# A change to a kernel

A Trainium2 kernel in raw Bass. Each change is traced through the code before it is run; then its result is given, and at the end why.

## The inputs

From the reference program:

~~~python
kernel_name = 'mk_dlrm_tower_d1_rec_r8_4de1dd'
~~~

The reference program's inputs, by name, type and shape:

~~~text
dense_ctx: float32 [1024, 16]
ids: int32 [1024, 39]
tbl_0: float32 [1000, 16]
tbl_1: float32 [125000, 16]
tbl_2: float32 [12500, 16]
tbl_3: float32 [12500, 16]
tbl_4: float32 [125000, 16]
tbl_5: float32 [1250, 16]
tbl_6: float32 [1000, 16]
tbl_7: float32 [12500, 16]
tbl_8: float32 [12500, 16]
tbl_9: float32 [125000, 16]
tbl_10: float32 [125000, 16]
tbl_11: float32 [12500, 16]
tbl_12: float32 [1000, 16]
tbl_13: float32 [1250, 16]
tbl_14: float32 [1000, 16]
tbl_15: float32 [125000, 16]
tbl_16: float32 [125000, 16]
tbl_17: float32 [1250, 16]
tbl_18: float32 [12500, 16]
tbl_19: float32 [12500, 16]
tbl_20: float32 [1250, 16]
tbl_21: float32 [1250, 16]
tbl_22: float32 [1250, 16]
tbl_23: float32 [12500, 16]
tbl_24: float32 [1250, 16]
tbl_25: float32 [125000, 16]
tbl_26: float32 [125000, 16]
tbl_27: float32 [125000, 16]
tbl_28: float32 [12500, 16]
tbl_29: float32 [1250, 16]
tbl_30: float32 [12500, 16]
tbl_31: float32 [125000, 16]
tbl_32: float32 [1000, 16]
tbl_33: float32 [1000, 16]
tbl_34: float32 [1250, 16]
tbl_35: float32 [12500, 16]
tbl_36: float32 [125000, 16]
tbl_37: float32 [125000, 16]
tbl_38: float32 [1000, 16]
W_top1: float32 [272, 512]
b_top1: float32 [512]
W_top2: float32 [512, 256]
b_top2: float32 [256]
W_top3: float32 [256, 1]
L0_rec_W0: float32 [128, 1521]
L0_rec_W1: float32 [128, 4992]
~~~

## The kernel

This version passes the check below.

~~~python
from contextlib import ExitStack
import concourse.bass as bass
from concourse import mybir
F32 = mybir.dt.float32
BF16 = mybir.dt.bfloat16
I32 = mybir.dt.int32
ALU = mybir.AluOpType
ACT = mybir.ActivationFunctionType
P = 128
FIELDS = 39
WIDTH = 16
BATCH = 1024
TILES = BATCH // P
CHUNKS = 4
CB = P // CHUNKS
COLS = WIDTH * CB
BLOCKS = 4
BB = CB // BLOCKS
PARTS = 3
R = 3
GROUPS = 7
PAIRS = R * FIELDS
GROUP_ROWS = [PAIRS] * 6 + [2 * FIELDS]
LEFTS, RIGHTS = 2, 4
ITEMS = LEFTS + RIGHTS
SUM_ORDER = [(0, 0), (0, 4), (1, 1), (1, 5), (2, 2), (2, 6), (3, 3)]
PF = PARTS * FIELDS
J = FIELDS + 1
H = 128
HID1, HID2 = 512, 256
M1, M2 = HID1 // P, HID2 // P
HALF = WIDTH // 2
SMALL = 16
SP = 125
DEPTHS = (8, 10)
BATCHES = ((0, 4), (4, 10), (10, 16))
HOTS = 4
HALF_SMALL = SMALL // 2
C_PICK = 0
C_SPREAD = C_PICK + ITEMS * PAIRS
C_IDENT = C_SPREAD + J
C_MASK = C_IDENT + P
C_ROWS = C_MASK + BB
C_ALL = C_ROWS + sum(DEPTHS)
def build(nc, ids, ids_small, tables, consts, w0a, w0b, w1, dense, wt1, wtd, b1, wt2, b2, wt3, out):
    depth = [t.shape[0] // SP for t in tables[0:SMALL]]
    first_slot = [sum(depth[0:f]) for f in range(SMALL + 1)]
    slots = first_slot[SMALL]
    rows_at = [sum(DEPTHS[0:DEPTHS.index(d)]) for d in depth]
    with ExitStack() as ctx:
        def sb(name, shape, dt=F32):
            return ctx.enter_context(nc.sbuf_tensor(name, shape, dt))
        def pb(name):
            return ctx.enter_context(nc.psum_tensor(name, [P, 512], F32))
        def sem(name):
            return ctx.enter_context(nc.semaphore(name))
        ids_sb = sb("ids_sb", [P, TILES, FIELDS], I32)
        rows_now = sb("rows_now", [P, 2, FIELDS], I32)
        consts_sb = sb("consts_sb", [P, C_ALL])
        consts_bf = sb("consts_bf", [P, C_MASK], BF16)
        emb = sb("emb", [P, 2, FIELDS, WIDTH])
        rest = sb("rest", [P, FIELDS, WIDTH])
        parts = sb("parts", [P, PARTS, FIELDS, WIDTH], BF16)
        cols = sb("cols", [P, P, WIDTH], BF16)
        left = sb("left", [P, LEFTS, COLS])
        pairs = sb("pairs", [P, 2, GROUPS, COLS])
        w0 = sb("w0", [P, GROUPS, H])
        w0_other = sb("w0_other", [P, GROUPS, H])
        w1_sb = sb("w1_sb", [P, FIELDS, H])
        spread_e = sb("spread_e", [P, 2, BLOCKS, J, BB])
        x1_sb = sb("x1_sb", [P, BLOCKS, H])
        gram = sb("gram", [P, J, P])
        z2_sb = sb("z2_sb", [P, P])
        dense_sb = sb("dense_sb", [WIDTH, BATCH])
        wtd_sb = sb("wtd_sb", [WIDTH, HID1])
        dense_part = sb("dense_part", [P, M1, BATCH])
        wt1_sb = sb("wt1_sb", [P, 2, HID1])
        b1_sb = sb("b1_sb", [P, M1])
        wt2_sb = sb("wt2_sb", [P, M1, HID2])
        b2_sb = sb("b2_sb", [P, M2])
        wt3_sb = sb("wt3_sb", [P, M2])
        hid1_sum = sb("hid1_sum", [P, M1, P])
        hid1 = sb("hid1", [P, M1, P])
        hid2 = sb("hid2", [P, M2, P])
        y_sb = sb("y_sb", [1, BATCH])
        F16 = mybir.dt.float16
        gram_flat = gram[:].rearrange("p j b -> p (j b)")
        small_tab = gram_flat[:, 0:slots * WIDTH].rearrange("p (m d) -> p m d", d=WIDTH)
        small_rest = gram_flat[:, slots * WIDTH:2 * slots * WIDTH].rearrange("p (m d) -> p m d", d=WIDTH)
        pairs_flat = pairs[:].rearrange("p u g n -> p (u g n)")
        small_words = slots * PARTS * WIDTH // 2
        small_parts = pairs_flat[:, 0:small_words].bitcast(BF16).rearrange("p (m a d) -> p m a d", a=PARTS, d=WIDTH)
        ids_words = SMALL * P // 2
        ids_f16 = pairs_flat[:, small_words:small_words + ids_words].bitcast(F16).rearrange("p (f b) -> p f b", b=P)
        ids_rep = pairs_flat[:, small_words + ids_words:small_words + 3 * ids_words].bitcast(I32)
        spread_flat = spread_e[:].rearrange("p u q j b -> p (u q j b)")
        rows_words = sum(DEPTHS) * P // 2
        row_numbers = spread_flat[:, 0:rows_words].bitcast(F16).rearrange("p (m b) -> p m b", b=P)
        hot = sb("hot", [P, HOTS, max(DEPTHS), P], BF16)
        pick_ps = [pb("pick_ps0"), pb("pick_ps1")]
        x1_ps = [pb("x1_ps0"), pb("x1_ps1")]
        gram_ps = [pb("gram_ps0"), pb("gram_ps1")]
        spread_ps = pb("spread_ps")
        misc_ps = pb("misc_ps")
        ids_loaded = sem("ids_loaded")
        consts_loaded = sem("consts_loaded")
        ids_rep_loaded = sem("ids_rep_loaded")
        small_loaded = [sem(f"small_loaded{n}") for n in range(len(BATCHES))]
        small_step = sem("small_step")
        small_rested = sem("small_rested")
        hot_done = sem("hot_done")
        hot_used = sem("hot_used")
        small_copied = sem("small_copied")
        dense_loaded = sem("dense_loaded")
        w0_loaded = sem("w0_loaded")
        w1_loaded = sem("w1_loaded")
        mlp_loaded = sem("mlp_loaded")
        constants_ready = sem("constants_ready")
        w0_ready = sem("w0_ready")
        dense_done = sem("dense_done")
        dense_copied = sem("dense_copied")
        rows_ready = sem("rows_ready")
        rows_seen = sem("rows_seen")
        gathered = [sem("gathered0"), sem("gathered1")]
        emb_read = sem("emb_read")
        split_step = sem("split_step")
        split_done = sem("split_done")
        turned = sem("turned")
        cols_copied = sem("cols_copied")
        cols_copied_2 = sem("cols_copied_2")
        picked = sem("picked")
        left_copied = sem("left_copied")
        pairs_done = sem("pairs_done")
        spread_done = sem("spread_done")
        diag_done = sem("diag_done")
        x1_done = sem("x1_done")
        x1_copied = sem("x1_copied")
        gram_done = sem("gram_done")
        gram_copied = sem("gram_copied")
        z2_done = sem("z2_done")
        z2_copied = sem("z2_copied")
        hid1_done = sem("hid1_done")
        hid1_added = sem("hid1_added")
        hid1_ready = sem("hid1_ready")
        hid2_done = sem("hid2_done")
        hid2_ready = sem("hid2_ready")
        score_done = sem("score_done")
        score_copied = sem("score_copied")
        stored = sem("stored")
        block = ctx.enter_context(nc.Block())
        def turned_view(bank):
            return bank[0:PF, :].bitcast(BF16).rearrange("p (d b) -> p b d", b=P)
        @block.sync
        def _(sp):
            sp.dma_start(ids_sb[:], ids).then_inc(ids_loaded, 16)
            sp.dma_start(ids_rep, ids_small.to_broadcast([P, SMALL * P])).then_inc(ids_rep_loaded, 16)
            sp.dma_start(consts_sb[:], consts).then_inc(consts_loaded, 16)
            for n, (lo, hi) in enumerate(BATCHES):
                for f in range(lo, hi):
                    sp.dma_start(small_tab[0:SP, first_slot[f]:first_slot[f + 1], :],
                                 tables[f].rearrange("(p m) d -> p m d", p=SP)).then_inc(small_loaded[n], 16)
                if n == 0:
                    for dst, src in ((dense_sb[:], dense), (wtd_sb[:], wtd), (b1_sb[:], b1)):
                        sp.dma_start(dst, src).then_inc(dense_loaded, 16)
            for dst, src in ((w0[0:PAIRS], w0a), (w0_other[0:PAIRS], w0b)):
                sp.dma_start(dst, src).then_inc(w0_loaded, 16)
            sp.dma_start(w1_sb[:], w1).then_inc(w1_loaded, 16)
            for dst, src in ((wt1_sb[:], wt1), (wt2_sb[:], wt2), (b2_sb[:], b2), (wt3_sb[:], wt3)):
                sp.dma_start(dst, src).then_inc(mlp_loaded, 16)
            sp.wait_ge(score_copied, TILES)
            sp.dma_start(out, y_sb[:]).then_inc(stored, 16)
            sp.wait_ge(stored, 16)
        @block.gpsimd
        def _(pool):
            def gather(k, parity, fields=range(FIELDS)):
                nc.gpsimd.tensor_copy(rows_now[:, parity:parity + 1, :], ids_sb[:, bass.ds(k, 1), :]
                                      ).then_inc(rows_ready, 1)
                pool.wait_ge(rows_ready, k + 1)
                pool.sem_inc(rows_seen, 1)
                for f in fields:
                    pool.indirect_dma_start(
                        out=emb[:, parity, f, :], out_offset=None, in_=tables[f],
                        in_offset=bass.IndirectOffsetOnAxis(ap=rows_now[:, parity, f:f + 1], axis=0),
                    ).then_inc(gathered[parity], 16)
            pool.wait_ge(ids_loaded, 16)
            gather(0, 0, range(SMALL, FIELDS))
            gather(1, 1)
            with pool.Fori(1, TILES // 2) as pair:
                k = 2 * pair
                pool.wait_ge(emb_read, k - 1)
                gather(k, 0)
                pool.wait_ge(emb_read, k)
                gather(k + 1, 1)
        @block.scalar
        def _(act):
            def small_batch_part(n, a):
                lo, hi = (first_slot[f] for f in BATCHES[n])
                if a == 0:
                    act.wait_ge(small_loaded[n], 16 * (BATCHES[n][1] - BATCHES[n][0]))
                else:
                    act.wait_ge(small_rested, 2 * n + 1)
                src = (small_tab, small_rest)[a]
                nc.scalar.copy(small_parts[0:SP, lo:hi, a, :], src[0:SP, lo:hi, :]).then_inc(small_step, 1)
            def copy_small(bank):
                act.wait_ge(hot_used, HALF_SMALL * (bank + 1))
                f = HALF_SMALL * bank
                nc.scalar.copy(parts[:, :, f:f + HALF_SMALL, :],
                               gram_ps[bank][:, 0:HALF_SMALL * PARTS * WIDTH].rearrange(
                                   "p (f a d) -> p a f d", a=PARTS, d=WIDTH)).then_inc(small_copied, 1)
            def copy_dense(steps):
                act.wait_ge(dense_loaded, 48)
                for n in steps:
                    m, half = n // 2, n % 2
                    act.wait_ge(dense_done, n + 1)
                    nc.scalar.activation(dense_part[:, m, half * 512:half * 512 + 512], x1_ps[n % 2][:],
                                         ACT.Identity, bias=b1_sb[:, m:m + 1]).then_inc(dense_copied, 1)
            def copy_cols(k):
                act.wait_ge(turned, 2 * k + 1)
                nc.scalar.copy(cols[0:PF, :, 0:HALF], turned_view(spread_ps)).then_inc(cols_copied, 1)
            def copy_left(c, first=False):
                for a in range(LEFTS):
                    act.wait_ge(picked, ITEMS * c + a + 1)
                    if a == 0 and not first:
                        act.wait_ge(pairs_done, RIGHTS * c)
                    nc.scalar.copy(left[0:PAIRS, a, :], pick_ps[a][0:PAIRS]).then_inc(left_copied, 1)
            def copy_x1(c, first=False):
                act.wait_ge(x1_done, c + 1)
                if not first:
                    act.wait_ge(gram_done, BLOCKS * c)
                return c
            def copy_x1_of(bank, c, first=False):
                copy_x1(c, first)
                nc.scalar.copy(x1_sb[:], x1_ps[bank][:].rearrange("p (q i) -> p q i", i=H)
                               ).then_inc(x1_copied, 1)
            def copy_gram(k, s, q):
                act.wait_ge(gram_done, BLOCKS * (CHUNKS * k + s) + q + 1)
                b = s * CB + q * BB
                nc.scalar.copy(gram[:, :, b:b + BB],
                               gram_ps[q % 2][:, 0:J * BB].rearrange("p (j b) -> p j b", b=BB)
                               ).then_inc(gram_copied, 1)
            def copy_z2(k):
                act.wait_ge(z2_done, k + 1)
                nc.scalar.copy(z2_sb[:], misc_ps[:, 0:P]).then_inc(z2_copied, 1)
            def relu_hid2(k, first=False):
                act.wait_ge(hid2_done, k + 1)
                if not first:
                    act.wait_ge(score_done, k)
                for m in range(M2):
                    nc.scalar.activation(hid2[:, m, :], misc_ps[:, m * P:(m + 1) * P], ACT.Relu,
                                         bias=b2_sb[:, m:m + 1]).then_inc(hid2_ready, 1)
            def copy_score(k):
                act.wait_ge(score_done, k + 1)
                nc.scalar.copy(y_sb[:, bass.ds(k * P, P)], misc_ps[0:1, 0:P]).then_inc(score_copied, 1)
            def tile(k, first=False, second=False, last=False):
                for s in range(CHUNKS):
                    c = CHUNKS * k + s
                    grams = not (first and s == 0)
                    gk, gs = (k - 1, CHUNKS - 1) if s == 0 else (k, s - 1)
                    if grams:
                        copy_x1_of(gs % 2, c - 1, first=first and s == 1)
                    if s == 1 and not first:
                        act.wait_ge(hid1_done, k)
                    if s < 3:
                        copy_left(c + 1)
                        for q in range(BLOCKS) if grams else ():
                            copy_gram(gk, gs, q)
                            if s == 2 and q == 2 and not first:
                                relu_hid2(k - 1, first=second)
                        if s == 0 and not first:
                            copy_z2(k - 1)
                    elif last:
                        for q in range(BLOCKS):
                            copy_gram(gk, gs, q)
                    else:
                        copy_cols(k + 1)
                        copy_gram(gk, gs, 0)
                        copy_left(c + 1)
                        copy_gram(gk, gs, 1)
                        copy_gram(gk, gs, 2)
                        copy_gram(gk, gs, 3)
                    if s == 3 and not first:
                        copy_score(k - 1)
            act.wait_ge(ids_rep_loaded, 16)
            nc.scalar.copy(ids_f16, ids_rep.rearrange("p (f b) -> p f b", b=P)).then_inc(small_step, 1)
            act.wait_ge(consts_loaded, 16)
            nc.scalar.copy(row_numbers, consts_sb[:, C_ROWS:C_ALL, None].to_broadcast([P, sum(DEPTHS), P])
                           ).then_inc(small_step, 1)
            small_batch_part(0, 0)
            small_batch_part(0, 1)
            copy_dense(range(0, 2))
            small_batch_part(1, 0)
            copy_dense(range(2, 4))
            small_batch_part(1, 1)
            small_batch_part(2, 0)
            copy_dense(range(4, 6))
            small_batch_part(2, 1)
            copy_dense(range(6, 8))
            copy_small(0)
            copy_small(1)
            act.wait_ge(constants_ready, 3)
            copy_cols(0)
            copy_left(0, first=True)
            act.wait_ge(mlp_loaded, 64)
            tile(0, first=True)
            tile(1, second=True)
            with act.Fori(2, TILES - 1) as k:
                tile(k)
            tile(TILES - 1, last=True)
            end = TILES - 1
            copy_x1_of((CHUNKS - 1) % 2, CHUNKS * TILES - 1)
            for q in range(BLOCKS):
                copy_gram(end, CHUNKS - 1, q)
            copy_z2(end)
            relu_hid2(end)
            copy_score(end)
        @block.vector
        def _(dve):
            def split(k, parity, first=False):
                at = SMALL if first else 0
                e, rest_e = emb[:, parity, at:, :], rest[:, at:, :]
                part = [parts[:, a, at:, :] for a in range(PARTS)]
                dve.wait_ge(gathered[parity], 8 * FIELDS * (k + 2 - parity) - (16 * SMALL if parity == 0 else 0))
                if not first:
                    dve.wait_ge(turned, 2 * k)
                nc.vector.tensor_copy(part[0], e).then_inc(split_step, 1)
                dve.wait_ge(split_step, 2 * k + 1)
                nc.vector.tensor_tensor(rest_e, e, part[0], ALU.subtract).then_inc(emb_read, 1)
                dve.wait_ge(emb_read, k + 1)
                nc.vector.tensor_copy(part[1], rest_e).then_inc(split_step, 1)
                dve.wait_ge(split_step, 2 * k + 2)
                nc.vector.tensor_tensor(part[2], rest_e, part[1], ALU.subtract).then_inc(split_done, 1)
            def small_rests(n, step):
                lo, hi = (first_slot[f] for f in BATCHES[n])
                rest_n, tab_n = small_rest[0:SP, lo:hi, :], small_tab[0:SP, lo:hi, :]
                part = [small_parts[0:SP, lo:hi, a, :] for a in range(PARTS)]
                dve.wait_ge(small_step, 2 + 2 * n + step + 1)
                if step == 0:
                    dve.wait_ge(small_loaded[n], 16 * (BATCHES[n][1] - BATCHES[n][0]))
                    nc.vector.tensor_tensor(rest_n, tab_n, part[0], ALU.subtract).then_inc(small_rested, 1)
                else:
                    nc.vector.tensor_tensor(part[2], rest_n, part[1], ALU.subtract).then_inc(small_rested, 1)
            def one_hot(f):
                if f >= HOTS:
                    dve.wait_ge(hot_used, f - HOTS + 1)
                nc.vector.tensor_tensor(hot[0:SP, f % HOTS, 0:depth[f], :],
                                        ids_f16[0:SP, f:f + 1, :].to_broadcast([SP, depth[f], P]),
                                        row_numbers[0:SP, rows_at[f]:rows_at[f] + depth[f], :],
                                        ALU.is_equal).then_inc(hot_done, 1)
            def copy_cols(k):
                dve.wait_ge(turned, 2 * k + 2)
                nc.vector.tensor_copy(cols[0:PF, :, HALF:WIDTH], turned_view(misc_ps)).then_inc(cols_copied_2, 1)
            def multiply(c, buf, b):
                dve.wait_ge(picked, ITEMS * c + LEFTS + b + 1)
                n = len(range(b, GROUPS, RIGHTS))
                nc.vector.tensor_tensor(pairs[0:PAIRS, buf, b:GROUPS:RIGHTS, :],
                                        pick_ps[b % 2][0:PAIRS, None, :].to_broadcast([PAIRS, n, COLS]),
                                        left[0:PAIRS, 0:n, :], ALU.mult).then_inc(pairs_done, 1)
            def diagonal(c, buf, first=False):
                dve.wait_ge(spread_done, c + 1)
                if not first:
                    dve.wait_ge(gram_done, BLOCKS * (c - 1))
                e = spread_ps[:, 0:BLOCKS * J].rearrange("p (q j) -> p q j", j=J)
                nc.vector.tensor_tensor(
                    spread_e[:, buf], e[:, :, :, None].to_broadcast([P, BLOCKS, J, BB]),
                    consts_sb[:, None, None, C_MASK:C_ROWS].to_broadcast([P, BLOCKS, J, BB]),
                    ALU.mult).then_inc(diag_done, 1)
            def hidden1(k, first=False):
                dve.wait_ge(hid1_done, k + 1)
                nc.vector.tensor_tensor(hid1_sum[:], misc_ps[:].rearrange("p (m b) -> p m b", b=P),
                                        dense_part[:, :, bass.ds(k * P, P)], ALU.add).then_inc(hid1_added, 1)
                dve.wait_ge(hid1_added, k + 1)
                if not first:
                    dve.wait_ge(hid2_done, k)
                nc.vector.tensor_scalar(hid1[:], hid1_sum[:], 0.0, None, ALU.max).then_inc(hid1_ready, 1)
            def chunk(c, buf, early=False, between=None):
                if not early:
                    dve.wait_ge(x1_done, c - 1)
                dve.wait_ge(left_copied, LEFTS * (c + 1))
                for b in range(RIGHTS):
                    multiply(c, buf, b)
                    if b == 0 and between is not None:
                        between()
            def tile(k, parity, first=False, second=False, last=False):
                for s in range(CHUNKS):
                    if s == 3 and last:
                        break
                    if s == 3:
                        copy_cols(k + 1)
                    mlp = None
                    if s == 1 and not first:
                        def mlp():
                            hidden1(k - 1, first=second)
                    chunk(CHUNKS * k + s + 1, (s + 1) % 2, early=first and s == 0, between=mlp)
                    diagonal(CHUNKS * k + s + 1, (s + 1) % 2, first=first and s == 0)
                    if s == (2 if first or second else 1) and not last:
                        split(k + 1, 1 - parity)
            dve.wait_ge(consts_loaded, 16)
            nc.vector.tensor_copy(consts_bf[:], consts_sb[:, 0:C_MASK]).then_inc(constants_ready, 1)
            nc.vector.memset(cols[96:P], 1.0).then_inc(constants_ready, 2)
            for n, (lo, hi) in enumerate(BATCHES):
                small_rests(n, 0)
                for f in range(lo, lo + 2):
                    one_hot(f)
                small_rests(n, 1)
                for f in range(lo + 2, hi):
                    one_hot(f)
            dve.wait_ge(w0_loaded, 32)
            nc.vector.tensor_tensor(w0[0:PAIRS], w0[0:PAIRS], w0_other[0:PAIRS], ALU.add).then_inc(w0_ready, 1)
            split(0, 0, first=True)
            dve.wait_ge(small_copied, 2)
            copy_cols(0)
            chunk(0, 0, early=True)
            diagonal(0, 0, first=True)
            tile(0, 0, first=True)
            dve.wait_ge(dense_copied, 2 * M1)
            tile(1, 1, second=True)
            with dve.Fori(1, TILES // 2 - 1) as pair:
                k = 2 * pair
                tile(k, 0)
                tile(k + 1, 1)
            tile(TILES - 2, 0)
            tile(TILES - 1, 1, last=True)
            hidden1(TILES - 1)
        @block.tensor
        def _(pe):
            def small_field(f):
                batch = next(n for n, (lo, hi) in enumerate(BATCHES) if lo <= f < hi)
                if f == BATCHES[batch][0]:
                    pe.wait_ge(small_rested, 2 * batch + 2)
                pe.wait_ge(hot_done, f + 1)
                at = f % HALF_SMALL * PARTS * WIDTH
                for m in range(depth[f]):
                    mm = nc.tensor.matmul(gram_ps[f // HALF_SMALL][:, at:at + PARTS * WIDTH],
                                          hot[0:SP, f % HOTS, m, :],
                                          small_parts[0:SP, first_slot[f] + m, :, :].rearrange("p a d -> p (a d)"),
                                          start=(m == 0), stop=(m == depth[f] - 1))
                mm.then_inc(hot_used, 1)
            def dense_products(steps):
                pe.wait_ge(dense_loaded, 48)
                for n in steps:
                    m, half = n // 2, n % 2
                    if n >= 2:
                        pe.wait_ge(dense_copied, n - 1)
                    nc.tensor.matmul(x1_ps[n % 2][:], wtd_sb[:, m * P:(m + 1) * P],
                                     dense_sb[:, half * 512:half * 512 + 512],
                                     start=True, stop=True).then_inc(dense_done, 1)
            def turn(k, half, first=False, used=None):
                if half == 0:
                    pe.wait_ge(split_done, k + 1)
                    if not first:
                        pe.wait_ge(diag_done, CHUNKS * k)
                elif used is not None:
                    pe.wait_ge(hid2_ready, M2 * used)
                out_ps = (spread_ps, misc_ps)[half][0:PF, :].bitcast(BF16)
                for n in range(HALF):
                    mm = nc.tensor.transpose(out_ps[:, n * P:(n + 1) * P],
                                             parts[:, :, :, half * HALF + n].rearrange("p a f -> p (a f)"),
                                             consts_bf[:, C_IDENT:C_IDENT + P])
                mm.then_inc(turned, 1)
            def spread(s, c, first=False):
                if not first:
                    pe.wait_ge(diag_done, c)
                for q in range(BLOCKS):
                    b = s * CB + q * BB
                    mm = nc.tensor.matmul(spread_ps[:, q * J:(q + 1) * J], cols[0:PF + 1, b:b + BB, :].rearrange("p b d -> p (b d)"),
                                          consts_bf[0:PF + 1, C_SPREAD:C_SPREAD + J], start=True, stop=True)
                mm.then_inc(spread_done, 1)
            def pick(k, s, c, m, first=False):
                if m == 0 and s == 0:
                    pe.wait_ge(cols_copied, k + 1)
                    pe.wait_ge(cols_copied_2, k + 1)
                if m < LEFTS:
                    if not first:
                        pe.wait_ge(pairs_done, RIGHTS * c + m - 1)
                elif m < 2 * LEFTS:
                    pe.wait_ge(left_copied, LEFTS * c + m - 1)
                else:
                    pe.wait_ge(pairs_done, RIGHTS * c + m - 3)
                at = C_PICK + m * PAIRS
                nc.tensor.matmul(pick_ps[m % 2][0:PAIRS, :], consts_bf[0:PF, at:at + PAIRS],
                                 cols[0:PF, s * CB:(s + 1) * CB, :], start=True, stop=True).then_inc(picked, 1)
            def sum_pairs(c, buf, step, early=False):
                b, g = SUM_ORDER[step]
                if g < RIGHTS:
                    pe.wait_ge(pairs_done, RIGHTS * c + b + 1)
                if step == 0 and not early:
                    pe.wait_ge(x1_copied, c - 1)
                n = GROUP_ROWS[g]
                for q in range(BLOCKS):
                    mm = nc.tensor.matmul(x1_ps[buf][:, q * H:(q + 1) * H],
                                          pairs[0:n, buf, g, q * P:(q + 1) * P], w0[0:n, g, :],
                                          start=(step == 0 and q == 0), stop=(step == GROUPS - 1),
                                          skip_group_check=True)
                if step == GROUPS - 1:
                    mm.then_inc(x1_done, 1)
            def gram_block(c, buf, q, early=False):
                if q == 0:
                    pe.wait_ge(x1_copied, c + 1)
                    pe.wait_ge(diag_done, c + 1)
                if not (early and q < 2):
                    pe.wait_ge(gram_copied, BLOCKS * c + q - 1)
                nc.tensor.matmul(gram_ps[q % 2][:, 0:J * BB], x1_sb[:, q, :],
                                 spread_e[:, buf, q].rearrange("p j b -> p (j b)"),
                                 start=True, stop=True).then_inc(gram_done, 1)
            def second_layer(k, first=False):
                if not first:
                    pe.wait_ge(score_copied, k)
                pe.wait_ge(gram_copied, CHUNKS * BLOCKS * (k + 1))
                for j in range(FIELDS):
                    mm = nc.tensor.matmul(misc_ps[:, 0:P], w1_sb[:, j, :], gram[:, j, :],
                                          start=(j == 0), stop=(j == FIELDS - 1))
                mm.then_inc(z2_done, 1)
            def mlp1(k):
                pe.wait_ge(z2_copied, k + 1)
                for m in range(M1):
                    at = misc_ps[:, m * P:(m + 1) * P]
                    nc.tensor.matmul(at, wt1_sb[:, 0, m * P:(m + 1) * P], gram[:, FIELDS, :], start=True, stop=False)
                    mm = nc.tensor.matmul(at, wt1_sb[:, 1, m * P:(m + 1) * P], z2_sb[:], start=False, stop=True)
                mm.then_inc(hid1_done, 1)
            def mlp2(k):
                pe.wait_ge(hid1_ready, k + 1)
                for m in range(M2):
                    for n in range(M1):
                        mm = nc.tensor.matmul(misc_ps[:, m * P:(m + 1) * P], wt2_sb[:, n, m * P:(m + 1) * P],
                                              hid1[:, n, :], start=(n == 0), stop=(n == M1 - 1))
                mm.then_inc(hid2_done, 1)
            def mlp3(k):
                pe.wait_ge(hid2_ready, M2 * (k + 1))
                for n in range(M2):
                    mm = nc.tensor.matmul(misc_ps[0:1, 0:P], wt3_sb[:, n:n + 1], hid2[:, n, :],
                                          start=(n == 0), stop=(n == M2 - 1))
                mm.then_inc(score_done, 1)
            early_picks = {0: (0, 1), 1: (2, 3), 2: (4,), 3: (5,)}
            late_picks = {2: (0, 1), 3: (2, 3), 4: (4,), 5: (5,)}
            picks = [early_picks] * (CHUNKS - 1) + [late_picks]
            def tile(k, first=False, second=False, last=False):
                for s in range(CHUNKS):
                    c = CHUNKS * k + s
                    buf, nbuf = s % 2, (s + 1) % 2
                    nk, ns = (k + 1, 0) if s == CHUNKS - 1 else (k, s + 1)
                    grams = not (first and s == 0)
                    prepare = not (last and s == CHUNKS - 1)
                    for g in range(GROUPS):
                        sum_pairs(c, buf, g, early=first and s < 2)
                        if s == CHUNKS - 1 and prepare and g < 2:
                            turn(nk, g, used=None if first else k)
                        if grams and 1 <= g <= BLOCKS:
                            gram_block(c - 1, nbuf, g - 1, early=first and s == 1)
                        if prepare and g in picks[s]:
                            for m in picks[s][g]:
                                pick(nk, ns, c + 1, m)
                        if prepare and g == 3:
                            spread(ns, c + 1)
                        if not first:
                            if s == 1 and g == 0:
                                mlp1(k - 1)
                            if s == 2 and g == 2:
                                mlp2(k - 1)
                            if s == 3 and g == 4:
                                mlp3(k - 1)
                    if not first and s == 0:
                        second_layer(k - 1, first=second)
            dense_products(range(0, 4))
            for f in range(0, 10):
                small_field(f)
            dense_products(range(4, 8))
            for f in range(10, SMALL):
                small_field(f)
            pe.wait_ge(small_copied, 2)
            pe.wait_ge(constants_ready, 3)
            pe.wait_ge(dense_copied, 2 * M1)
            turn(0, 0, first=True)
            turn(0, 1)
            for m in range(ITEMS):
                pick(0, 0, 0, m, first=True)
            spread(0, 0, first=True)
            pe.wait_ge(w0_ready, 1)
            tile(0, first=True)
            pe.wait_ge(w1_loaded, 16)
            pe.wait_ge(mlp_loaded, 64)
            tile(1, second=True)
            with pe.Fori(2, TILES - 1) as k:
                tile(k)
            tile(TILES - 1, last=True)
            end = TILES - 1
            for q in range(BLOCKS):
                gram_block(CHUNKS * TILES - 1, (CHUNKS - 1) % 2, q)
            second_layer(end)
            mlp1(end)
            mlp2(end)
            mlp3(end)
def constants():
    import numpy as np
    c = np.zeros((P, C_ALL), np.float32)
    for part in range(PARTS):
        for r in range(R):
            for k in range(FIELDS):
                at = C_PICK + r * FIELDS + k
                for a in range(LEFTS):
                    c[part * FIELDS + (k - r - R * RIGHTS * a) % FIELDS, at + a * PAIRS] = 1
                for b in range(RIGHTS):
                    c[part * FIELDS + (k + R * b) % FIELDS, at + (LEFTS + b) * PAIRS] = 1
        for j in range(FIELDS):
            c[part * FIELDS + j, C_SPREAD + j] = 1
    c[PF, C_SPREAD + FIELDS] = 1
    c[:, C_IDENT:C_IDENT + P] = np.eye(P)
    for p in range(P):
        c[p, C_MASK + p // WIDTH] = 1
    at = C_ROWS
    for depth in DEPTHS:
        c[0:SP, at:at + depth] = np.arange(SP * depth).reshape(SP, depth)
        at += depth
    return c
def pair_fields():
    import numpy as np
    r = np.arange(PAIRS) // FIELDS
    k = np.arange(PAIRS) % FIELDS
    g = np.arange(GROUPS)[:, None]
    return (k - r - R * RIGHTS * (g // RIGHTS)) % FIELDS, (k + R * (g % RIGHTS)) % FIELDS
def kernel(**inputs):
    import numpy as np
    import concourse.bacc as bacc
    from concourse.bass_utils import run_bass_kernel_spmd
    x = {n: np.asarray(a) for n, a in inputs.items()}
    order = sorted(range(FIELDS), key=lambda f: x[f"tbl_{f}"].shape[0])
    lf, rt = pair_fields()
    used = np.arange(PAIRS)[None, :] < np.array(GROUP_ROWS)[:, None]
    w = x["L0_rec_W0"].reshape(H, FIELDS, FIELDS)[:, order][:, :, order]
    ids = x["ids"][:, order]
    w0a = np.where(used[:, :, None], w[:, lf, rt].transpose(1, 2, 0), np.float32(0)).transpose(1, 0, 2)
    w0b = np.where((used & (lf != rt))[:, :, None], w[:, rt, lf].transpose(1, 2, 0), np.float32(0)).transpose(1, 0, 2)
    arrays = {
        "ids": ids.reshape(TILES, P, FIELDS).transpose(1, 0, 2),
        "ids_small": ids[0:P, 0:SMALL].T.reshape(1, SMALL * P),
        **{f"tbl_{f}": x[f"tbl_{f}"] for f in range(FIELDS)},
        "consts": constants(),
        "w0a": w0a,
        "w0b": w0b,
        "w1": x["L0_rec_W1"].reshape(H, H, FIELDS)[:, :, order].transpose(1, 2, 0),
        "dense": x["dense_ctx"].T,
        "wt1": x["W_top1"][0:2 * H].reshape(2, H, HID1).transpose(1, 0, 2),
        "wtd": x["W_top1"][2 * H:],
        "b1": x["b_top1"].reshape(M1, P).T,
        "wt2": x["W_top2"].reshape(M1, P, HID2).transpose(1, 0, 2),
        "b2": x["b_top2"].reshape(M2, P).T,
        "wt3": x["W_top3"].reshape(M2, P).T,
    }
    nc = bacc.Bacc("TRN2", target_bir_lowering=False, num_devices=1)
    aps = {}
    for name, a in arrays.items():
        arrays[name] = np.ascontiguousarray(a)
        aps[name] = nc.dram_tensor(f"{name}_dram", a.shape, mybir.dt.from_np(a.dtype), kind="ExternalInput").ap()
    out = nc.dram_tensor("y_dram", (1, BATCH), F32, kind="ExternalOutput").ap()
    build(nc, aps["ids"], aps["ids_small"], [aps[f"tbl_{f}"] for f in order],
          *[aps[n] for n in ("consts", "w0a", "w0b", "w1", "dense", "wt1", "wtd", "b1", "wt2", "b2", "wt3")], out)
    r = run_bass_kernel_spmd(nc, [{f"{n}_dram": a for n, a in arrays.items()}], core_ids=[0])
    return r.results[0]["y_dram"].reshape(BATCH, 1)
~~~

## The check

Each version is built for the chip and then run in the instruction-level simulator with its race detector on. The run must end, and the outputs must be finite and agree with the reference within bounds. A version can fail by a data race, a semaphore race, a deadlock, NaN or inf, wrong values, a read of memory that it has not written, or a refusal by the build. The simulator fills memory that was never written with NaN and refuses most reads of bytes that still belong to an earlier tile.

## Change 1, to the kernel above

~~~diff
--- before.py
+++ after.py
@@ -17,13 +17,11 @@
 BLOCKS = 4
 BB = CB // BLOCKS
 PARTS = 3
-R = 3
-GROUPS = 7
-PAIRS = R * FIELDS
-GROUP_ROWS = [PAIRS] * 6 + [2 * FIELDS]
-LEFTS, RIGHTS = 2, 4
-ITEMS = LEFTS + RIGHTS
-SUM_ORDER = [(0, 0), (0, 4), (1, 1), (1, 5), (2, 2), (2, 6), (3, 3)]
+ITEMS = 4
+LEFTS = 3
+MEMBERS = [(0, 0), (0, 1), (0, 2), (1, 2), (0, 3), (1, 3), (2, 3)]
+GROUPS = len(MEMBERS)
+FIRST_GROUP = [[right for _, right in MEMBERS].index(m) for m in range(ITEMS)]
 PF = PARTS * FIELDS
 J = FIELDS + 1
 H = 128
@@ -37,7 +35,7 @@
 HOTS = 4
 HALF_SMALL = SMALL // 2
 C_PICK = 0
-C_SPREAD = C_PICK + ITEMS * PAIRS
+C_SPREAD = C_PICK + ITEMS * P
 C_IDENT = C_SPREAD + J
 C_MASK = C_IDENT + P
 C_ROWS = C_MASK + BB
@@ -162,7 +160,7 @@
                 if n == 0:
                     for dst, src in ((dense_sb[:], dense), (wtd_sb[:], wtd), (b1_sb[:], b1)):
                         sp.dma_start(dst, src).then_inc(dense_loaded, 16)
-            for dst, src in ((w0[0:PAIRS], w0a), (w0_other[0:PAIRS], w0b)):
+            for dst, src in ((w0[:], w0a), (w0_other[:], w0b)):
                 sp.dma_start(dst, src).then_inc(w0_loaded, 16)
             sp.dma_start(w1_sb[:], w1).then_inc(w1_loaded, 16)
             for dst, src in ((wt1_sb[:], wt1), (wt2_sb[:], wt2), (b2_sb[:], b2), (wt3_sb[:], wt3)):
@@ -217,12 +215,12 @@
             def copy_cols(k):
                 act.wait_ge(turned, 2 * k + 1)
                 nc.scalar.copy(cols[0:PF, :, 0:HALF], turned_view(spread_ps)).then_inc(cols_copied, 1)
-            def copy_left(c, first=False):
-                for a in range(LEFTS):
+            def copy_left(c, which, first=False):
+                for a in which:
                     act.wait_ge(picked, ITEMS * c + a + 1)
                     if a == 0 and not first:
-                        act.wait_ge(pairs_done, RIGHTS * c)
-                    nc.scalar.copy(left[0:PAIRS, a, :], pick_ps[a][0:PAIRS]).then_inc(left_copied, 1)
+                        act.wait_ge(pairs_done, ITEMS * c)
+                    nc.scalar.copy(left[:, a, :], pick_ps[a % 2][:]).then_inc(left_copied, 1)
             def copy_x1(c, first=False):
                 act.wait_ge(x1_done, c + 1)
                 if not first:
@@ -261,9 +259,12 @@
                     if s == 1 and not first:
                         act.wait_ge(hid1_done, k)
                     if s < 3:
-                        copy_left(c + 1)
-                        for q in range(BLOCKS) if grams else ():
-                            copy_gram(gk, gs, q)
+                        copy_left(c + 1, (0, 1))
+                        for q in range(BLOCKS):
+                            if q == 2:
+                                copy_left(c + 1, (2,))
+                            if grams:
+                                copy_gram(gk, gs, q)
                             if s == 2 and q == 2 and not first:
                                 relu_hid2(k - 1, first=second)
                         if s == 0 and not first:
@@ -274,10 +275,10 @@
                     else:
                         copy_cols(k + 1)
                         copy_gram(gk, gs, 0)
-                        copy_left(c + 1)
-                        copy_gram(gk, gs, 1)
-                        copy_gram(gk, gs, 2)
-                        copy_gram(gk, gs, 3)
+                        copy_left(c + 1, (0, 1))
+                        for q in range(1, BLOCKS):
+                            copy_gram(gk, gs, q)
+                        copy_left(c + 1, (2,))
                     if s == 3 and not first:
                         copy_score(k - 1)
             act.wait_ge(ids_rep_loaded, 16)
@@ -292,14 +293,13 @@
             copy_dense(range(2, 4))
             small_batch_part(1, 1)
             small_batch_part(2, 0)
-            copy_dense(range(4, 6))
             small_batch_part(2, 1)
-            copy_dense(range(6, 8))
+            copy_dense(range(4, 8))
             copy_small(0)
             copy_small(1)
             act.wait_ge(constants_ready, 3)
             copy_cols(0)
-            copy_left(0, first=True)
+            copy_left(0, range(LEFTS), first=True)
             act.wait_ge(mlp_loaded, 64)
             tile(0, first=True)
             tile(1, second=True)
@@ -349,12 +349,14 @@
             def copy_cols(k):
                 dve.wait_ge(turned, 2 * k + 2)
                 nc.vector.tensor_copy(cols[0:PF, :, HALF:WIDTH], turned_view(misc_ps)).then_inc(cols_copied_2, 1)
-            def multiply(c, buf, b):
-                dve.wait_ge(picked, ITEMS * c + LEFTS + b + 1)
-                n = len(range(b, GROUPS, RIGHTS))
-                nc.vector.tensor_tensor(pairs[0:PAIRS, buf, b:GROUPS:RIGHTS, :],
-                                        pick_ps[b % 2][0:PAIRS, None, :].to_broadcast([PAIRS, n, COLS]),
-                                        left[0:PAIRS, 0:n, :], ALU.mult).then_inc(pairs_done, 1)
+            def multiply(c, buf, m):
+                dve.wait_ge(picked, ITEMS * c + m + 1)
+                dve.wait_ge(left_copied, LEFTS * c + min(m + 1, LEFTS))
+                n = max(m, 1)
+                at = FIRST_GROUP[m]
+                nc.vector.tensor_tensor(pairs[:, buf, at:at + n, :],
+                                        pick_ps[m % 2][:, None, :].to_broadcast([P, n, COLS]),
+                                        left[:, 0:n, :], ALU.mult).then_inc(pairs_done, 1)
             def diagonal(c, buf, first=False):
                 dve.wait_ge(spread_done, c + 1)
                 if not first:
@@ -375,10 +377,9 @@
             def chunk(c, buf, early=False, between=None):
                 if not early:
                     dve.wait_ge(x1_done, c - 1)
-                dve.wait_ge(left_copied, LEFTS * (c + 1))
-                for b in range(RIGHTS):
-                    multiply(c, buf, b)
-                    if b == 0 and between is not None:
+                for m in range(ITEMS):
+                    multiply(c, buf, m)
+                    if m == 1 and between is not None:
                         between()
             def tile(k, parity, first=False, second=False, last=False):
                 for s in range(CHUNKS):
@@ -394,9 +395,9 @@
                     diagonal(CHUNKS * k + s + 1, (s + 1) % 2, first=first and s == 0)
                     if s == (2 if first or second else 1) and not last:
                         split(k + 1, 1 - parity)
+            nc.vector.memset(cols[96:P], 1.0).then_inc(constants_ready, 2)
             dve.wait_ge(consts_loaded, 16)
             nc.vector.tensor_copy(consts_bf[:], consts_sb[:, 0:C_MASK]).then_inc(constants_ready, 1)
-            nc.vector.memset(cols[96:P], 1.0).then_inc(constants_ready, 2)
             for n, (lo, hi) in enumerate(BATCHES):
                 small_rests(n, 0)
                 for f in range(lo, lo + 2):
@@ -404,9 +405,9 @@
                 small_rests(n, 1)
                 for f in range(lo + 2, hi):
                     one_hot(f)
+            split(0, 0, first=True)
             dve.wait_ge(w0_loaded, 32)
-            nc.vector.tensor_tensor(w0[0:PAIRS], w0[0:PAIRS], w0_other[0:PAIRS], ALU.add).then_inc(w0_ready, 1)
-            split(0, 0, first=True)
+            nc.vector.tensor_tensor(w0[:], w0[:], w0_other[:], ALU.add).then_inc(w0_ready, 1)
             dve.wait_ge(small_copied, 2)
             copy_cols(0)
             chunk(0, 0, early=True)
@@ -469,29 +470,24 @@
                 if m == 0 and s == 0:
                     pe.wait_ge(cols_copied, k + 1)
                     pe.wait_ge(cols_copied_2, k + 1)
-                if m < LEFTS:
-                    if not first:
-                        pe.wait_ge(pairs_done, RIGHTS * c + m - 1)
-                elif m < 2 * LEFTS:
-                    pe.wait_ge(left_copied, LEFTS * c + m - 1)
-                else:
-                    pe.wait_ge(pairs_done, RIGHTS * c + m - 3)
-                at = C_PICK + m * PAIRS
-                nc.tensor.matmul(pick_ps[m % 2][0:PAIRS, :], consts_bf[0:PF, at:at + PAIRS],
+                if m < 2 and not first:
+                    pe.wait_ge(pairs_done, ITEMS * c + m - 1)
+                elif m >= 2:
+                    pe.wait_ge(pairs_done, ITEMS * c + m - 1)
+                at = C_PICK + m * P
+                nc.tensor.matmul(pick_ps[m % 2][:], consts_bf[0:PF, at:at + P],
                                  cols[0:PF, s * CB:(s + 1) * CB, :], start=True, stop=True).then_inc(picked, 1)
-            def sum_pairs(c, buf, step, early=False):
-                b, g = SUM_ORDER[step]
-                if g < RIGHTS:
-                    pe.wait_ge(pairs_done, RIGHTS * c + b + 1)
-                if step == 0 and not early:
+            def sum_pairs(c, buf, g, early=False):
+                if g in FIRST_GROUP:
+                    pe.wait_ge(pairs_done, ITEMS * c + FIRST_GROUP.index(g) + 1)
+                if g == 0 and not early:
                     pe.wait_ge(x1_copied, c - 1)
-                n = GROUP_ROWS[g]
                 for q in range(BLOCKS):
                     mm = nc.tensor.matmul(x1_ps[buf][:, q * H:(q + 1) * H],
-                                          pairs[0:n, buf, g, q * P:(q + 1) * P], w0[0:n, g, :],
-                                          start=(step == 0 and q == 0), stop=(step == GROUPS - 1),
+                                          pairs[:, buf, g, q * P:(q + 1) * P], w0[:, g, :],
+                                          start=(g == 0 and q == 0), stop=(g == GROUPS - 1),
                                           skip_group_check=True)
-                if step == GROUPS - 1:
+                if g == GROUPS - 1:
                     mm.then_inc(x1_done, 1)
             def gram_block(c, buf, q, early=False):
                 if q == 0:
@@ -530,8 +526,8 @@
                     mm = nc.tensor.matmul(misc_ps[0:1, 0:P], wt3_sb[:, n:n + 1], hid2[:, n, :],
                                           start=(n == 0), stop=(n == M2 - 1))
                 mm.then_inc(score_done, 1)
-            early_picks = {0: (0, 1), 1: (2, 3), 2: (4,), 3: (5,)}
-            late_picks = {2: (0, 1), 3: (2, 3), 4: (4,), 5: (5,)}
+            early_picks = {0: (0, 1), 2: (2,), 3: (3,)}
+            late_picks = {2: (0, 1), 4: (2,), 5: (3,)}
             picks = [early_picks] * (CHUNKS - 1) + [late_picks]
             def tile(k, first=False, second=False, last=False):
                 for s in range(CHUNKS):
@@ -563,9 +559,9 @@
             dense_products(range(0, 4))
             for f in range(0, 10):
                 small_field(f)
-            dense_products(range(4, 8))
             for f in range(10, SMALL):
                 small_field(f)
+            dense_products(range(4, 8))
             pe.wait_ge(small_copied, 2)
             pe.wait_ge(constants_ready, 3)
             pe.wait_ge(dense_copied, 2 * M1)
@@ -589,17 +585,28 @@
             mlp1(end)
             mlp2(end)
             mlp3(end)
+def quads():
+    n = FIELDS - 3
+    u = [n, n + 1, n + 2]
+    sets = []
+    for t in range(n):
+        sets.append((t, (t + 2) % n, (t + 10) % n, (t + 17) % n))
+        sets.append((t, (t + 3) % n, (t + 14) % n, (t + 23) % n))
+        sets.append((u[t % 3], t, (t + 1) % n, (t + 5) % n))
+    for t in range(6):
+        for six in ((0, 6, 12, 18), (0, 6, 24, 30), (12, 18, 24, 30)):
+            sets.append(tuple(t + x for x in six))
+    sets.append((u[0], u[1], u[2], 0))
+    sets.append(sets[0])
+    assert len(sets) == P
+    return sets
 def constants():
     import numpy as np
     c = np.zeros((P, C_ALL), np.float32)
     for part in range(PARTS):
-        for r in range(R):
-            for k in range(FIELDS):
-                at = C_PICK + r * FIELDS + k
-                for a in range(LEFTS):
-                    c[part * FIELDS + (k - r - R * RIGHTS * a) % FIELDS, at + a * PAIRS] = 1
-                for b in range(RIGHTS):
-                    c[part * FIELDS + (k + R * b) % FIELDS, at + (LEFTS + b) * PAIRS] = 1
+        for row, fields in enumerate(quads()):
+            for m, f in enumerate(fields):
+                c[part * FIELDS + f, C_PICK + m * P + row] = 1
         for j in range(FIELDS):
             c[part * FIELDS + j, C_SPREAD + j] = 1
     c[PF, C_SPREAD + FIELDS] = 1
@@ -613,18 +620,26 @@
     return c
 def pair_fields():
     import numpy as np
-    r = np.arange(PAIRS) // FIELDS
-    k = np.arange(PAIRS) % FIELDS
-    g = np.arange(GROUPS)[:, None]
-    return (k - r - R * RIGHTS * (g // RIGHTS)) % FIELDS, (k + R * (g % RIGHTS)) % FIELDS
+    q = np.array(quads())
+    left = np.stack([q[:, a] for a, _ in MEMBERS])
+    right = np.stack([q[:, b] for _, b in MEMBERS])
+    used = np.zeros(left.shape, bool)
+    seen = set()
+    for g, (a, b) in enumerate(MEMBERS):
+        for row in range(P):
+            pair = frozenset((left[g, row], right[g, row]))
+            if (len(pair) == 1) == (a == b) and pair not in seen:
+                used[g, row] = True
+                seen.add(pair)
+    assert len(seen) == FIELDS * (FIELDS + 1) // 2
+    return left, right, used
 def kernel(**inputs):
     import numpy as np
     import concourse.bacc as bacc
     from concourse.bass_utils import run_bass_kernel_spmd
     x = {n: np.asarray(a) for n, a in inputs.items()}
     order = sorted(range(FIELDS), key=lambda f: x[f"tbl_{f}"].shape[0])
-    lf, rt = pair_fields()
-    used = np.arange(PAIRS)[None, :] < np.array(GROUP_ROWS)[:, None]
+    lf, rt, used = pair_fields()
     w = x["L0_rec_W0"].reshape(H, FIELDS, FIELDS)[:, order][:, :, order]
     ids = x["ids"][:, order]
     w0a = np.where(used[:, :, None], w[:, lf, rt].transpose(1, 2, 0), np.float32(0)).transpose(1, 0, 2)
~~~

### Trace

1. The diff, hunk by hunk.
- Constants: ITEMS 4, LEFTS 3, MEMBERS, GROUPS 7, FIRST_GROUP; PAIRS, R, RIGHTS, GROUP_ROWS, SUM_ORDER removed.
- C_SPREAD: pick block becomes 4*128 columns.
- sync: w0 and w0_other loads cover 128 partitions.
- ACT `copy_left`: takes `which`, bank `a % 2`; its place in `tile`.
- ACT prologue: `copy_dense(range(4, 8))` after `small_batch_part(2, 1)`; three left copies for chunk 0.
- DVE: `multiply`, `chunk`, memset order, split before the w0 add.
- PE: `pick` waits, `sum_pairs`, pick schedule, dense products 4..7 after all small fields.
- Host: `quads`, `constants`, `pair_fields`.

2. Constants. The right members are [0,1,2,2,3,3,3], so FIRST_GROUP = [0,1,2,4]. `n = max(m, 1)`: m=0 fills group 0 from left 0; m=1 group 1; m=2 groups 2,3 from lefts 0,1; m=3 groups 4,5,6 from lefts 0,1,2. This equals MEMBERS entry by entry. No printed line still uses a removed name.

3. Do the quads cover 780 pairs, so that `assert len(seen) == ...` holds? Modulo 36, (0,2,10,17) gives differences 2,10,17,8,15,7. (0,3,14,23) gives 3,14,13,11,16,9. (0,1,5) gives 1,5,4. Left over: 6, 12, 18. Those live in the residue classes mod 6, and the three quads per class pair {0,6},{12,18},{24,30} two at a time, covering all 15 pairs. Each u[j] meets t, t+1, t+5 with t≡j mod 3, which are all three residues, so all 36 fields. (36,37,38,0) covers the u pairs. Member 0 takes 0..35 and 36..38, so all 39 squares exist. Count: 108+18+2 = 128. Both asserts hold.

4. Weights. `w[:, lf, rt]` is (128,7,128), transposed to (7,128,H), then (128,7,H), which matches `w0[:]` of [128,7,128]. Duplicate pairs are zeroed by `used`; the transposed weight is added only where lf != rt. Each pair is counted once.

5. Space. left grows 2048 bytes; consts_sb shrinks by 760 and consts_bf by 380. A sum of all buffers is about 166,500 bytes per partition, far below 208 KiB. PSUM stays at eight banks.

6. Newly used partitions 117..127. `pick_ps[m % 2][:]` is written whole by a 128-column stationary; `left[:, a, :]`, pairs and w0 are then written whole. The consts rows come from the DMA, with zeros where unset. Nothing unwritten is read.

7. Prologue. small_step: ids 1, rows 2, then 3..8 for the parts. `small_batch_part(2, 1)` needs small_rested 5, i.e. DVE `small_rests(2, 0)`, needing small_step 7 and hot_used up to 6 from one_hot(9). PE fields 4,5 need small_rested 4, available. one_hot(15) wants hot_used 12; field 11 wants small_rested 6, which needs step 8, and ACT issues that before `copy_dense(range(4, 8))`. PE then runs dense n=4 with dense_copied 3, and ACT copies 4..7. No cycle is left there.

8. memset first, then the consts copy: increments 2 and 1, every wait is for 3, so both are complete. ACT writes cols only after `act.wait_ge(constants_ready, 3)`; DVE's copy waits turned, which PE posts after the same wait. Split before the w0 add touches fields 16.. only; copy_small writes 0..15.

9. Do the bank waits of `pick` protect the old contents? m=0 of chunk c overwrites item 2 of c-1: wait 4c-1 is multiply(c-1,2), itself behind left_copied 3(c-1)+3, so the ACT reader is done too. m=1 overwrites item 3: wait 4c, multiply(c-1,3), which has no ACT reader. m=2 overwrites item 0: 4c+1, multiply(c,0), behind left_copied 3c+1. m=3: 4c+2, multiply(c,1), behind 3c+2. With first=True at c=0, m=0,1 skip and m=2,3 wait 1 and 2. ACT and DVE never share a pick bank, since `left_copied, LEFTS * c + min(m + 1, LEFTS)` places each multiply after the same item's copy; item 3's wait leaves left 2 finished. The Trainium skill's PSUM page makes same-bank, same-quadrant accesses of two engines an error, read against read included; these waits order them.

10. left reuse: for a=0 ACT waits pairs_done 4c, all four multiplies of chunk c-1. Copies 1 and 2 follow that wait on the queue. pairs[buf] reuse: `x1_done, c - 1` means sum c-2 finished; chunks 0 and 1 are first uses. The small data aliased in pairs is released by `small_copied, 2`.

11. sum_pairs waits: g0 4c+1, g1 4c+2, g2 4c+3 (also covers g3), g4 4c+4 (also covers g5, g6). Only g=0,q=0 clears the x1 bank; q=1..3 find clear bits and overwrite, later groups add.

12. Deadlock at c=0: PE picks 0,1; ACT copies left 0; DVE multiply 0 gives pairs_done 1; pick 2; ACT left 2 waits picked 3; multiply 1; pick 3; multiply 2 waits left 3. Moves. Tile 0, s=0 has no grams, yet `if q == 2` still copies left 2.

13. Middle trip, s=1, c=4k+1. PE g0: picks 0,1 of c+1, then mlp1(k-1), needing z2_copied k from ACT's s=0 end. ACT waits hid1_done k, copies lefts 0,1. DVE multiplies 0 and 1, then hidden1. PE g1 gram0, g2 gram1 and pick 2, g3 gram2, pick 3, spread. ACT copies gram 0,1, left 2, gram 2,3. gram2 needs copy of gram0, gram3 needs copy of gram1, both earlier in ACT's order. At s=2 relu_hid2 follows gram 2; mlp2 at g2 needs hid1_ready from the preceding chunk. It flows.

14. s=3: turns at g0,g1; ACT copy_cols, gram0; picks 0,1 at g2; ACT lefts 0,1; gram2 at g3 needs gram0's copy; gram3 at g4 needs gram1's copy, which sits after lefts 0,1, whose picks are already issued. Pick 2 at g4 needs multiply 0; ACT copies grams 2,3 before left 2, and gram3 precedes pick 2 on PE. Next chunk's pick 0 needs multiply 2, hence left 2, reachable. mlp3 writes misc_ps at g4, after pick 0's `cols_copied_2` wait at g2, so DVE's read is over. spread at g3 follows the cols_copied wait.

15. Last tile: DVE breaks at s=3, PE's prepare is false, ACT takes the grams without `copy_cols` or left copies. Counts end at 128 pairs_done and 96 left_copied, matching.

16. Weighing. No fault met. The riskiest new access is PE's pick 0 over item 2's bank, which two engines read; `pe.wait_ge(pairs_done, ITEMS * c + m - 1)` together with multiply's left_copied wait closes it. The forecast is a pass.

Verdict before the run: it passes the check (chance of passing: 93 in 100).

### Result

The version passed the check.

## Why change 1 passed

A near version failed with a data race:

~~~text
PsumBankConflict: PSUM bank conflict (core 0): DVE READ(pick_ps1) and the earlier Activation READ(pick_ps1) both use PSUM bank 1, partitions 0-31, and nothing orders them: the earlier instruction is Activation instruction #21 and engine DVE is only synchronized with Activation instructions through #20.
Prior Instruction I-595 : ACT TensorCopy wait:S[picked]>=2 out=[dt.float32@left_set+512:[[1536, 128], [1, 512]]] in=[dt.float32@pick_ps1_set:[[512, 128], [1, 512]]]  update:S[left_copied]++1
[cut]
~~~

From that version to this one:

~~~diff
--- before.py
+++ after.py
@@ -352,6 +352,6 @@
             def multiply(c, buf, m):
                 dve.wait_ge(picked, ITEMS * c + m + 1)
+                dve.wait_ge(left_copied, LEFTS * c + min(m + 1, LEFTS))
                 n = max(m, 1)
-                dve.wait_ge(left_copied, LEFTS * c + n)
                 at = FIRST_GROUP[m]
                 nc.vector.tensor_tensor(pairs[:, buf, at:at + n, :],
@@ -473,9 +473,6 @@
                 if m < 2 and not first:
                     pe.wait_ge(pairs_done, ITEMS * c + m - 1)
-                    if m == 0:
-                        pe.wait_ge(left_copied, LEFTS * c)
                 elif m >= 2:
                     pe.wait_ge(pairs_done, ITEMS * c + m - 1)
-                    pe.wait_ge(left_copied, LEFTS * c + m - 1)
                 at = C_PICK + m * P
                 nc.tensor.matmul(pick_ps[m % 2][:], consts_bf[0:PF, at:at + P],
~~~

The easiest place to break is a pick bank with two readers. ACT copies item `a` out of `pick_ps[a % 2]`, and DVE multiplies from `pick_ps[m % 2]`, so items 0, 1 and 2 are each read by both engines. The deciding rule, stated by the message and by the Trainium skill's PSUM page, is that two engines may not touch one bank and quadrant unordered, reads included.

The near version waited for `LEFTS * c + n` with `n = max(m, 1)`, which counts only the left operands used. For m=1 in chunk 0 that is 1, so the copy of left 0 is finished but the copy of left 1 may still be reading bank 1. The message shows that copy: `wait:S[picked]>=2`, reading `pick_ps1`, updating `left_copied`. The DVE reader is likely multiply 1, since m=3 waited for 3. Item 2 had the same gap in bank 0: it waited for 2 and needs 3.

`dve.wait_ge(left_copied, LEFTS * c + min(m + 1, LEFTS))` gives 1, 2, 3, 3, so each multiply follows its own item's copy. It also carries the PE waits that were dropped. Pick 2 waits for multiply 0, hence left 3c+1. Pick 3 waits for multiply 1, hence 3c+2. The next chunk's pick 0 waits for multiply 2, hence all three copies.

On a chip. No chip run of this version is shown, and a pass in the simulator leaves that open.

The trace in hindsight. The forecast was right. Step 9 decided it: it placed each multiply behind the same item's copy by `min(m + 1, LEFTS)`, named read against read as a conflict, and derived PE's order from `pairs_done`. The near version's message confirms that this wait is needed.

Recounted: thresholds 4c-1, 4c, 4c+1, 4c+2 for the picks; 128 quads; 166,512 bytes; 128 `pairs_done` and 96 `left_copied`.

Step 16 ranked pick 0's overwrite as riskiest, while the near run failed on the two reads of `pick_ps1`; `multiply`'s `left_copied` wait, which step 16 also names, closes the two reads, and together with PE's `pairs_done` wait it closes the overwrite; the `pairs_done` line alone stood in the near version too. The pass settles the doubts about the reordered prologue and the s=3 schedule in the simulator only.

To carry over. When a PSUM bank is both copied by ACT and read directly by DVE, check that DVE's wait counts the copy of that same bank, and not only the copies whose results it uses. When PE's own waits on those copies are dropped, check that the remaining wait implies each of them.
